# A change to a kernel

A Trainium2 kernel in raw Bass. Each change is traced through the code before it is run; then its result is given, and at the end why.

## The inputs

From the reference program:

~~~python
kernel_name = 'mk_gnn_resnorm_d4_gnn_r8_4a4dd9'
~~~

The reference program's inputs, by name, type and shape:

~~~text
x: float32 [6250, 128]
src: int32 [106250]
dst: int32 [106250]
edge_attr_64: float32 [106250, 64]
node_vec: float32 [6250]
L0_gnn_Wrel1: float32 [512, 128]
L0_gnn_brel1: float32 [512]
L0_gnn_Wroot1: float32 [512, 128]
L0_gnn_g1: float32 [512]
L0_gnn_b1: float32 [512]
L0_gnn_Wrel2: float32 [512, 512]
L0_gnn_brel2: float32 [512]
L0_gnn_Wroot2: float32 [512, 512]
L0_gnn_g2: float32 [512]
L0_gnn_b2: float32 [512]
L0_gnn_Wcls: float32 [128, 512]
L0_gnn_bcls: float32 [128]
L1_gnn_W1: float32 [128, 128]
L1_gnn_b1: float32 [128]
L1_gnn_W2: float32 [128, 128]
L3_gnn_Wl: float32 [128, 128]
L3_gnn_bl: float32 [128]
L3_gnn_Wr: float32 [128, 128]
L3_gnn_br: float32 [128]
L3_gnn_We: float32 [64, 128]
L3_gnn_att: float32 [4, 32]
L3_gnn_bias_out: float32 [128]
L3_gnn_gn_weight: float32 [128]
L3_gnn_gn_bias: float32 [128]
L3_gnn_gn_mean_scale: float32 [128]
~~~

## The kernel

This version passes the check below. Parts that the changes do not touch are left out, as marked.

~~~python
import concourse.bass as bass
from concourse import mybir
from contextlib import ExitStack
F32 = mybir.dt.float32
BF16 = mybir.dt.bfloat16
I32 = mybir.dt.int32
ALU = mybir.AluOpType
ACT = mybir.ActivationFunctionType
AX = mybir.AxisListType
N = 6250
E = 106250
F = 128
DH = 512
DE = 64
HEADS = 4
C = F // HEADS
FN = F + 1
FH = F + HEADS
P = 128
# ... lines 20 to 25 left out
U = 16
GS = 4
NG = U // GS
# ... lines 29 to 39 left out
FX = F + 2 * HEADS + DE
# ... lines 41 to 46 left out
W = 2 * F + 1
# ... lines 48 to 55 left out
class Memory:
    def __init__(self, nc, ctx):
        self.nc, self.ctx, self.sems = nc, ctx, []
# ... lines 59 to 63 left out
    def sb(self, name, shape, dt=F32):
        return self.ctx.enter_context(self.nc.sbuf_tensor(name, shape, dt))
    def bank(self, name):
        return self.ctx.enter_context(self.nc.psum_tensor(name, [P, 512], F32))
# ... lines 68 to 74 left out
def prepare(nc, g, a):
    with ExitStack() as ctx:
# ... lines 77 to 102 left out
        start_ps = m.bank("start_ps")
        tr_ps = [m.bank(f"tr_ps{i}") for i in range(2)]
# ... lines 105 to 123 left out
        with nc.Block() as block:
# ... lines 125 to 185 left out
            def _(s):
# ... lines 187 to 198 left out
                s.dma_start(g.T[:, :], g.trow[0:SPX].unsqueeze(0)).then_inc(s_Tl, 16)
# ... lines 200 to 216 left out
            def _(v):
# ... lines 218 to 234 left out
                for T in range(1, NT):
                    link(v.tensor_scalar(less[:, :], dst_f[:, :], float(T * P), 0.0, ALU.is_lt, ALU.add,
                                         accum_out=cnt[:, T - 1:T]))
# ... lines 238 to 243 left out
                for b in range(KB):
                    col = slice(b, b + 1)
# ... lines 246 to 279 left out
def max_pass(nc, g, tag, table, acc, clear=False):
    with ExitStack() as ctx:
        m = Memory(nc, ctx)
        ring = m.sb(f"ring{tag}", [P, U, W])
# ... lines 284 to 293 left out
        hotT = m.sb(f"hotT{tag}", [P, 2, GS * P], BF16)
# ... lines 295 to 300 left out
        msgT = [m.bank(f"msgT{tag}{i}") for i in range(2)]
        runT = [m.bank(f"runT{tag}{i}") for i in range(2)]
        sel = [m.bank(f"sel{tag}{i}") for i in range(2)]
        where = [m.bank(f"where{tag}{i}") for i in range(2)]
# ... lines 305 to 328 left out
        with nc.Block() as block:
            @block.gpsimd
            def _(p):
                if clear:
                    p.memset(zero[:, :], 0.0).then_inc(s_zero, 1)
                def body(it):
                    for k in range(U):
# ... lines 336 to 342 left out
                        p.indirect_dma_start(out=ring[:, k, :], out_offset=None, in_=table,
# ... lines 344 to 362 left out
            def _(s):
# ... lines 364 to 371 left out
                def places(turn, G, q):
# ... lines 373 to 381 left out
                    s.activation(hotT[:, q % 2, :], apart[:, :], ACT.Relu, scale=-1.0, bias=1.0).then_inc(s_hotT, 1)
# ... lines 383 to 386 left out
                def body(it):
                    for q in range(NG):
# ... lines 389 to 393 left out
                        for k in range(GS):
                            ins = s.activation(sgn[:, q % 2, k, :], ring[:, q * GS + k, F:2 * F], ACT.Copy,
# ... lines 396 to 405 left out
            def _(t):
# ... lines 407 to 428 left out
                def positions(G, q):
                    t.load(regs, g.T[0:1, bass.ds(G * GS, GS)])
                    T = [t.snap(r, min_val=0, max_val=NT - 1) for r in regs]
                    wait(t, s_hotT, G + 1)
                    wait(t, s_c, (G - 2) * NCH + 1)
                    for k in range(GS):
                        ins = t.matmul(where[q % 2][:, 3 * k:3 * k + 3], hotT[:, q % 2, k * P:(k + 1) * P],
                                       g.pos3.rearrange("p t i -> p (t i)")[:, bass.ds(T[k] * 3, 3)], start=True, stop=True)
# ... lines 437 to 453 left out
            def _(v):
# ... lines 455 to 463 left out
                def load_tiles(G):
                    v.load(aregs, g.T[0:1, bass.ds(G * GS, GS)])
# ... lines 466 to 474 left out
                def add(G, q, k, T):
# ... lines 476 to 478 left out
                    to = acc[:, bass.ds(T[k] * P, P)]
                    v.tensor_tensor(to, to, sel[q % 2][:, k * P:(k + 1) * P], ALU.add).then_inc(s_acc, 1)
                def message(G, q, k):
# ... lines 482 to 485 left out
                    ins = v.scalar_tensor_tensor(
                        out=msg[:, q % 2, k, :], in0=ring[:, q * GS + k, 0:F], scalar=w2[:, q % 2, k:k + 1],
# ... lines 488 to 490 left out
                def step(it, q, last=0):
# ... lines 492 to 494 left out
                    at = lambda lag: (G - lag, (q - lag) % NG)
                    new, adds, msgs = on(0), on(4), on(1)
                    if adds:
                        A = [v.snap(r, min_val=0, max_val=NT - 1) for r in aregs]
                        for k in range(GS):
                            add(*at(4), k, A)
# ... lines 501 to 504 left out
                    if on(2):
                        scan(*at(2), it if q >= 2 else it - 1, ((q - 2) % NG) // 2)
                    if on(3):
                        load_tiles(G - 3)
                    if new:
# ... lines 510 to 515 left out
                        poss = ring[:, q * GS:(q + 1) * GS, 2 * F]
# ... lines 517 to 523 left out
                    if msgs:
                        message(*at(1), 0)
                        message(*at(1), 1)
# ... lines 527 to 529 left out
                    if msgs:
                        message(*at(1), 2)
                        message(*at(1), 3)
# ... lines 533 to 551 left out
        self.eng, self.sem, self.base, self.per, self.n = eng, sem, it * per, per, 0
# ... lines 553 to 576 left out
HT = -(-ET // NTP)
def layer0(nc, g, a, tag, first, second):
    with ExitStack() as ctx:
        m = Memory(nc, ctx)
        KD = DH // P
        sb = lambda name, shape: m.sb(name + tag, shape)
# ... lines 583 to 600 left out
        tr = [m.bank(f"tr{tag}{j}") for j in range(2)]
        big = [m.bank(f"big{tag}{j}") for j in range(2)]
        small = [m.bank(f"small{tag}{j}") for j in range(2)]
        s_w = m.sem("s_w" + tag)
# ... lines 605 to 628 left out
        with nc.Block() as block:
            @block.sync
            def _(s):
                for to, of in loads:
                    s.dma_start(to, of).then_inc(s_w, 16)
                def body(it):
                    for j in range(2):
                        T = it * 2 + j
                        if first:
                            act.wait(s, it, "h1T", j)
                            s.dma_start(g.hT[bass.ds(T * P, P), :], hT[0][:, j, :]).then_inc(s_store[j], 16)
                            act.wait(s, it, "hr", j)
                            for q in range(KD):
                                s.dma_start(g.hq[q][bass.ds(T * P, P), 0:F], hr[:, j, q * F:(q + 1) * F]
                                            ).then_inc(s_store[j], 16)
                        if second:
                            if not isinstance(it, int):
                                pe.wait(s, it - 1, "h2", j)
                            s.dma_start(hT[0][:, j, :], g.hT[bass.ds(T * P, P), :]).then_inc(s_load[j], 16)
                            s.dma_start(agg2[:, j, :].rearrange("p (q n) -> p q n", q=KD),
                                        g.agg2[:, :, bass.ds(T * P, P)].rearrange("q p n -> p q n")
# ... lines 650 to 698 left out
            def _(t):
                t.wait_ge(s_w, 16 * len(loads))
# ... lines 701 to 753 left out
            def _(v):
                v.wait_ge(s_w, 16 * len(loads))
# ... lines 756 to 811 left out
def first_layer(nc, g, a):
# ... lines 813 to 815 left out
    with ExitStack() as ctx:
# ... lines 817 to 834 left out
        tr = [m.bank(f"trb{j}") for j in range(2)]
        big = [m.bank(f"bigb{j}") for j in range(2)]
        small = [m.bank(f"smallb{j}") for j in range(2)]
        s_w, s_chain, s_go = m.sem("s_wb"), m.sem("s_chainb"), m.sem("s_gob")
# ... lines 839 to 855 left out
        with nc.Block() as block:
# ... lines 857 to 868 left out
            def _(s):
                for to, of in loads:
                    s.dma_start(to, of).then_inc(s_w, 16)
# ... lines 872 to 881 left out
            def _(s):
                s.wait_ge(s_w, 16 * len(loads))
# ... lines 884 to 921 left out
            def _(t):
                t.wait_ge(s_w, 16 * len(loads))
# ... lines 924 to 973 left out
            def _(v):
                v.wait_ge(s_w, 16 * len(loads))
                def body(it):
                    ch = Chain(v, s_chain, it, LINKS)
                    counted = [0]
                    def count(n):
                        for c in range(counted[0], counted[0] + n):
# ... lines 981 to 990 left out
                            if k == HT - 1:
# ... lines 992 to 994 left out
                                at = bass.ds((it * 2 + i) * HT, HT)
# ... lines 996 to 998 left out
                                v.tensor_tensor(move[:, :], move[:, :], g.other[:, at], ALU.bitwise_and).then_inc(s_cv, 1)
                                v.wait_ge(s_cv, (it * 2 + i) * 4 + 3)
                                v.tensor_tensor(place[:, i, :], g.place[:, at], move[:, :], ALU.bitwise_xor).then_inc(s_cv, 1)
# ... lines 1002 to 1074 left out
def all_have_equal(nc, g):
    CH = 512
    chunks = [(lo, min(CH, N - lo)) for lo in range(0, N, CH)]
    with ExitStack() as ctx:
# ... lines 1079 to 1083 left out
        shown = [m.bank(f"shown{i}") for i in range(2)]
# ... lines 1085 to 1107 left out
def sum_pass(nc, g, tag, table, acc):
    with ExitStack() as ctx:
        m = Memory(nc, ctx)
        ring = m.sb(f"ring{tag}", [P, U, FN])
        idx = m.sb(f"idx{tag}", [P, U], I32)
        hot = m.sb(f"hot{tag}", [P, NG, GS, P])
        sel = [[m.bank(f"sel{tag}{i}{j}") for j in range(2)] for i in range(2)]
# ... lines 1115 to 1119 left out
        with nc.Block() as block:
            @block.gpsimd
            def _(p):
                p.memset(ring[:, :, :], 1.0).then_inc(s_one, 1)
                p.wait_ge(s_one, 1)
                def body(it):
                    for k in range(U):
# ... lines 1127 to 1133 left out
                        p.indirect_dma_start(out=ring[:, k, 0:F], out_offset=None, in_=table,
# ... lines 1135 to 1138 left out
            def _(t):
                t.wait_ge(s_one, 1)
                def body(it):
                    for q in range(NG):
# ... lines 1143 to 1146 left out
                        for k in range(GS):
                            ins = t.matmul(sel[q % 2][k // 2][:, (k % 2) * FN:(k % 2 + 1) * FN], hot[:, q, k, :],
                                           ring[:, q * GS + k, :], start=True, stop=True)
# ... lines 1150 to 1152 left out
            def _(v):
# ... lines 1154 to 1160 left out
                def add(G, q):
                    v.load(regs, g.T[0:1, bass.ds(G * GS, GS)])
                    T = [v.snap(r, min_val=0, max_val=NT - 1) for r in regs]
                    wait(v, s_sel, G + 1)
                    for k in range(GS):
                        wait(v, s_acc, G * GS + k)
                        to = acc[:, bass.ds(T[k] * FN, FN)]
# ... lines 1168 to 1201 left out
def scatter_pass(nc, g):
    HP = U * P // 2
    with ExitStack() as ctx:
# ... lines 1205 to 1208 left out
        hotT = m.sb("hotT2", [P, 2, GS * P])
        same = m.sb("same2", [P, 2, GS, P])
# ... lines 1211 to 1213 left out
        before = m.sb("before2", [P, GS])
# ... lines 1215 to 1219 left out
        vps = [m.bank(f"vps2{i}") for i in range(2)]
        sps = [m.bank(f"sps2{i}") for i in range(2)]
# ... lines 1222 to 1235 left out
        with nc.Block() as block:
# ... lines 1237 to 1263 left out
            def _(s):
# ... lines 1265 to 1267 left out
                def body(it):
                    for h in range(2):
                        if not isinstance(it, int):
                            s.wait_ge(s_same, it * NG - NG + 2 * h + 2)
                        at = bass.ds(it * (U * P) + h * HP, HP)
                        s.dma_start(dstb[:, h, :], g.drelflat[at].partition_broadcast(P)).then_inc(s_b[h], 16)
                        s.dma_start(srcb[:, h, :], g.srcflat[at].partition_broadcast(P)).then_inc(s_b[h], 16)
# ... lines 1275 to 1292 left out
            def _(t):
# ... lines 1294 to 1302 left out
                def body(it):
                    for q in range(NG):
                        G = it * NG + q
                        t.load(regs, g.T[0:1, bass.ds(G * GS, GS)])
                        T = [t.snap(r, min_val=0, max_val=NT - 1) for r in regs]
                        wait(t, s_hot, G + 1)
                        wait(t, s_vc, G - 1)
                        for k in range(GS):
                            ins = t.matmul(vps[q % 2][:, k * F:(k + 1) * F], hotT[:, q % 2, k * P:(k + 1) * P],
                                           g.xflat[:, bass.ds(T[k] * F, F)], start=True, stop=True)
# ... lines 1313 to 1318 left out
            def _(v):
# ... lines 1320 to 1322 left out
                def body(it):
                    for q in range(NG):
# ... lines 1325 to 1330 left out
                        v.tensor_scalar(hotT[:, q % 2, :], dstb[:, h, off:off + GS * P], g.iota_p[:, :], None,
# ... lines 1332 to 1373 left out
def dense_tables(nc, g, a):
    with ExitStack() as ctx:
# ... lines 1376 to 1389 left out
        first, after = m.sb("first_t", [P, KB]), m.sb("after_t", [P, KB])
# ... lines 1391 to 1393 left out
        tr = [m.bank(f"trt{i}") for i in range(2)]
        badp = m.bank("badp")
# ... lines 1396 to 1494 left out
def dense_sum(nc, g):
# ... lines 1496 to 1500 left out
    with ExitStack() as ctx:
# ... lines 1502 to 1510 left out
        ps = [m.bank(f"pss{i}") for i in range(BANKS)]
# ... lines 1512 to 1516 left out
        with nc.Block() as block:
# ... lines 1518 to 1525 left out
            def _(t):
                t.wait_ge(s_x, SPLIT)
                def tile(S, b, k):
                    wait(t, s_add, S - BANKS + 1)
                    for T in range(NT):
                        ins = t.matmul(ps[b * WC + k][:, 0:3 * F + 1], mat[:, b, T, k * P:(k + 1) * P],
                                       x3[:, T, 0:3 * F + 1], start=T == 0, stop=T == NT - 1)
# ... lines 1533 to 1552 left out
            def _(v):
# ... lines 1554 to 1560 left out
                for c in range(NT // part):
                    at = slice(c * part, (c + 1) * part)
                    r = rest[:, c % 2, :, :]
                    hi, mid, lo = (x3[:, at, i * F:(i + 1) * F] for i in range(3))
                    link(v.tensor_copy(hi, x2[:, at, :]))
                    v.wait_ge(s_x, n)
                    link(v.tensor_tensor(r, x2[:, at, :], hi, ALU.subtract))
# ... lines 1568 to 1611 left out
def dense_pass(nc, g):
# ... lines 1613 to 1616 left out
    with ExitStack() as ctx:
# ... lines 1618 to 1622 left out
        ps = [m.bank(f"psd{i}") for i in range(4)]
        s_x, s_ld, s_pe, s_add = m.sem("s_xd"), [m.sem(f"s_ldd{i}") for i in range(2)], m.sem("s_ped"), m.sem("s_addd")
        tmp = m.sb("tmpd", [P, 4, F])
        with nc.Block() as block:
# ... lines 1627 to 1645 left out
            def _(t):
                t.wait_ge(s_x, 4 * NT // part)
                def tile(S, b, k):
                    wait(t, s_add, S - 3)
                    for T in range(NT):
                        ins = t.matmul(ps[k][:, 0:3 * F], mat[:, b, T, k * P:(k + 1) * P],
                                       x3[:, T, :, :].rearrange("p i f -> p (i f)"), start=T == 0, stop=T == NT - 1)
# ... lines 1653 to 1662 left out
            def _(v):
# ... lines 1664 to 1668 left out
                for c in range(NT // part):
                    at = slice(c * part, (c + 1) * part)
                    r = rest[:, c % 2, :, :]
                    link(v.tensor_copy(x3[:, at, 0, :], g.x[:, at, :]))
                    v.wait_ge(s_x, n)
                    link(v.tensor_tensor(r, g.x[:, at, :], x3[:, at, 0, :], ALU.subtract))
                    v.wait_ge(s_x, n)
                    link(v.tensor_copy(x3[:, at, 1, :], r))
                    v.wait_ge(s_x, n)
                    link(v.tensor_tensor(x3[:, at, 2, :], r, x3[:, at, 1, :], ALU.subtract))
# ... lines 1679 to 1705 left out
def layer3_nodes(nc, g, a):
    with ExitStack() as ctx:
# ... lines 1708 to 1713 left out
        tr = [m.bank(f"tr3{j}") for j in range(2)]
        lr = [m.bank(f"lr3{j}") for j in range(2)]
        s_w = m.sem("s_w3")
# ... lines 1717 to 1720 left out
        with nc.Block() as block:
            @block.sync
            def _(s):
                for c, (w, b) in enumerate((("L3_gnn_Wl", "L3_gnn_bl"), ("L3_gnn_Wr", "L3_gnn_br"))):
                    s.dma_start(wlr[:, c, :], a[w][:, :]).then_inc(s_w, 16)
                    s.dma_start(bias[:, c, :], a[b].partition_broadcast(P)).then_inc(s_w, 16)
# ... lines 1727 to 1736 left out
            @block.scalar
            def _(s):
                def body(it):
                    for j in range(2):
                        if not isinstance(it, int):
                            pe.wait(s, it - 1, "xT", j)
                        s.activation(xs[:, j, :], g.xflat[:, bass.ds((it * 2 + j) * F, F)], ACT.Copy).then_inc(act.sem, 1)
                    for j in range(2):
                        pe.wait(s, it, "xT", j)
                        s.activation(xT[:, j, :], tr[j][:, 0:P], ACT.Copy).then_inc(act.sem, 1)
                turns(s, body, HALF_TILES)
            @block.tensor
            def _(t):
                t.wait_ge(s_w, 64)
                def body(it):
                    for j in range(2):
                        act.wait(t, it, "xs", j)
                        t.transpose(tr[j][:, 0:P], xs[:, j, :], g.ident[:, :]).then_inc(pe.sem, 1)
                    for j in range(2):
                        act.wait(t, it, "xT", j)
                        if not isinstance(it, int):
                            dve.wait(t, it - 1, "xr", j)
                        t.matmul(lr[j][:, 0:2 * F], xT[:, j, :], wlr[:, :, :].rearrange("p c f -> p (c f)"),
                                 start=True, stop=True).then_inc(pe.sem, 1)
                turns(t, body, HALF_TILES)
            @block.vector
            def _(v):
                v.wait_ge(s_w, 64)
                def part(it, j, i):
                    return g.xr3[:, bass.ds((it * 2 + j) * 3 * F + i * F, F)]
                def body(it):
                    J = range(2)
                    for j in J:
                        pe.wait(v, it, "lr", j)
                        if not isinstance(it, int):
                            v.wait_ge(s_store[j], it * 32)
                        v.tensor_tensor(xl[:, j, :], lr[j][:, 0:F], bias[:, 0, :], ALU.add).then_inc(dve.sem, 1)
                    for j in J:
                        v.tensor_tensor(xr[:, j, :], lr[j][:, F:2 * F], bias[:, 1, :], ALU.add).then_inc(dve.sem, 1)
                    for j in J:
                        dve.wait(v, it, "xr", j)
                        v.tensor_copy(part(it, j, 0), xr[:, j, :]).then_inc(dve.sem, 1)
                    for j in J:
                        dve.wait(v, it, "hi", j)
                        v.tensor_tensor(rest[:, j, :], xr[:, j, :], part(it, j, 0), ALU.subtract).then_inc(dve.sem, 1)
                    for j in J:
                        dve.wait(v, it, "rest", j)
                        v.tensor_copy(part(it, j, 1), rest[:, j, :]).then_inc(dve.sem, 1)
                    for j in J:
                        dve.wait(v, it, "mid", j)
                        v.tensor_tensor(part(it, j, 2), rest[:, j, :], part(it, j, 1), ALU.subtract).then_inc(dve.sem, 1)
                turns(v, body, HALF_TILES)
def score_pass(nc, g, a):
    HP = 2 * GS * P
    with ExitStack() as ctx:
        m = Memory(nc, ctx)
# ... lines 1793 to 1799 stand in the diff
        leaky = m.sb("leaky3", [P, 2, GS * F])
        weighted = m.sb("weighted3", [P, 2, GS * F])
        nodes = m.sb("minus_p3", [P, 1])
        zps = [m.bank(f"zps3{i}") for i in range(2)]
        s_ini = m.sem("s_ini3")
        s_g = [m.sem(f"s_g3{i}") for i in range(NG)]
        s_b = [m.sem(f"s_b3{i}") for i in range(2)]
        s_ea = [m.sem(f"s_ea3{i}") for i in range(NG)]
        s_rows = [m.sem(f"s_rows3{i}") for i in range(NG)]
        s_apart = m.sem("s_apart3")
        s_hotT = m.sem("s_hotT3")
        s_z = m.sem("s_z3")
        s_zd = m.sem("s_zd3")
        s_lk = m.sem("s_lk3")
        s_w = m.sem("s_wt3")
        s_sc = m.sem("s_sc3")
        s_go = m.sem("s_go3")
        s_idx = m.sem("s_idx3")
        def slot(it, q):
            return it * (NG3 // NG) + q // NG
        with nc.Block() as block:
            @block.gpsimd
            def _(p):
                def body(it):
                    for q in range(NG3):
                        G, c = it * NG3 + q, q % NG
                        if q % NG == 0:
                            p.wait_ge(s_idx, it * 2 + q // NG + 1)
                            p.sem_inc(s_go, 1)
                        if not (isinstance(it, int) and q < NG):
                            p.wait_ge(s_zd, G - NG + 1)
                            p.sem_inc(s_go, 1)
                            p.wait_ge(s_rows[c], 16 * slot(it, q))
                            p.sem_inc(s_go, 1)
                        for k in range(GS):
                            p.indirect_dma_start(out=ring[:, c, k, :], out_offset=None, in_=g.xl_rows[0:N, :],
                                                 in_offset=bass.IndirectOffsetOnAxis(ap=idx[:, q * GS + k:q * GS + k + 1], axis=0)
                                                 ).then_inc(s_g[c], 16)
                turns(p, body, TURNS3)
            @block.sync
            def _(s):
                regs = [s.alloc_register(f"t3{j}") for j in range(GS)]
                def keep(it, q):
                    s.wait_ge(s_g[q % NG], 64 * (slot(it, q) + 1))
                    s.dma_start(g.rows[bass.ds((it * NG3 + q) * GS, GS), :, :].rearrange("k e f -> e k f"),
                                ring[:, q % NG, :, :]).then_inc(s_rows[q % NG], 16)
                def body(it):
                    first = isinstance(it, int)
                    for q in range(NG3):
                        G, c = it * NG3 + q, q % NG
                        if q % 2 == 0:
                            h = q // 2 % 2
                            wait(s, s_apart, G - 2)
                            s.dma_start(dstb[:, h, :], g.drelflat[bass.ds(G * (GS * P), HP)].partition_broadcast(P)
                                        ).then_inc(s_b[h], 16)
                        s.load(regs, g.t[0:1, bass.ds(G * GS, GS)])
# ... lines 1856 to 1862 stand in the diff
                turns(s, body, TURNS3)
                keep(TURNS3 - 1, NG3 - 1)
                for c in range(NG):
                    s.wait_ge(s_rows[c], 16 * TURNS3 * (NG3 // NG))
            @block.scalar
            def _(s):
                s.wait_ge(s_ini, 1)
                def body(it):
                    for q in range(NG3):
                        G, c = it * NG3 + q, q % 2
                        h, off = q // 2 % 2, (q % 2) * GS * P
                        if q % 2 == 0:
                            s.wait_ge(s_b[h], 16 * (it * (NG3 // 4) + q // 4 + 1))
                        wait(s, s_hotT, G)
                        s.activation(apartT[:, :], dstb[:, h, off:off + GS * P], ACT.Abs, bias=nodes[:, :]
                                     ).then_inc(s_apart, 1)
                        wait(s, s_z, G - 1)
                        wait(s, s_apart, G + 1)
                        s.activation(hotT[:, c, :], apartT[:, :], ACT.Relu, scale=-1.0, bias=1.0).then_inc(s_hotT, 1)
                turns(s, body, TURNS3)
            @block.tensor
            def _(t):
                regs = [t.alloc_register(f"v3{j}") for j in range(GS)]
                def body(it):
                    for q in range(NG3):
                        G, c, b = it * NG3 + q, q % NG, q % 2
                        t.load(regs, g.T[0:1, bass.ds(G * GS, GS)])
                        T = [t.snap(r, min_val=0, max_val=NT - 1) for r in regs]
# ... lines 1891 to 1902 stand in the diff
            def _(v):
                v.tensor_scalar(nodes[:, :], g.iota_p[:, :], -1.0, None, ALU.mult).then_inc(s_ini, 1)
                v.tensor_copy(idx[:, :], g.src_f[:, 0:U3]).then_inc(s_idx, 2)
                def next_indices(it, h):
                    v.tensor_copy(idx[:, h * U3 // 2:(h + 1) * U3 // 2],
                                  g.src_f[:, bass.ds((it + 1) * U3 + h * U3 // 2, U3 // 2)]).then_inc(s_idx, 1)
                def heads(it, q):
                    G = it * NG3 + q
                    wait(v, s_w, G + 1)
                    to = g.score[:, :].rearrange("p (c h j) -> p c h j", h=HEADS, j=BLK)[:, GS * q:GS * (q + 1), :, bass.ds(it, 1)]
                    v.tensor_reduce(to.rearrange("p c h o -> p c (h o)"),
                                    weighted[:, q % 2, :].rearrange("p (k h c) -> p k h c", h=HEADS, c=C), AX.X, ALU.add
                                    ).then_inc(s_sc, 1)
                def step(it, q, new=True):
                    G, c, b = it * NG3 + q, q % NG, q % 2
                    first = isinstance(it, int) and it == 0
                    old = not (first and q < 1)
                    if new:
                        wait(v, s_z, G + 1)
                        v.wait_ge(s_g[c], 64 * (slot(it, q) + 1))
                        wait(v, s_lk, G - 1)
                        v.tensor_tensor(z[:, b, :], zps[b][:, :], ring[:, c, :, :].rearrange("p k f -> p (k f)"), ALU.add
                                        ).then_inc(s_zd, 1)
                        if q % NG == NG - 1:
                            next_indices(it, q // NG)
                    if old:
                        heads(it if q else it - 1, (q - 1) % NG3)
                    if new:
                        wait(v, s_zd, G + 1)
                        wait(v, s_w, G - 1)
                        v.scalar_tensor_tensor(out=leaky[:, b, :], in0=z[:, b, :], scalar=0.2, in1=z[:, b, :],
                                               op0=ALU.mult, op1=ALU.max).then_inc(s_lk, 1)
                    if new:
                        wait(v, s_lk, G + 1)
                        wait(v, s_sc, G - 1)
                        v.tensor_tensor(weighted[:, b, :].rearrange("p (k f) -> p k f", k=GS),
                                        leaky[:, b, :].rearrange("p (k f) -> p k f", k=GS), bc_mid(g.att[:, :], GS),
                                        ALU.mult).then_inc(s_w, 1)
                def body(it):
                    for q in range(NG3):
                        step(it, q)
                turns(v, body, TURNS3)
                step(TURNS3, 0, False)
def segment_weights(nc, g):
    with ExitStack() as ctx:
        m = Memory(nc, ctx)
        reset = m.sb("reset6", [HJ, LEN + 1])
        early, late = m.sb("early6", [HJ, LEN]), m.sb("late6", [HJ, LEN])
        S = m.sb("S6", [HJ, LEN])
        run = m.sb("run6", [HJ, LEN])
        top = m.sb("top6", [HJ, LEN])
        four = m.sb("four6", [HJ, 4])
        row = m.sb("row6", [1, 4, HEADS, BLK])
        lim = m.sb("lim6", [1, 2, 2, HEADS, BLK])
        carry = m.sb("carry6", [1, 2, HEADS, BLK])
        bound = m.sb("bound6", [HJ, 2])
        inS = [m.bank(f"inS6{i}") for i in range(2)]
        outE = [m.bank(f"outE6{i}") for i in range(2)]
        outM = [m.bank(f"outM6{i}") for i in range(2)]
        small = m.bank("small6")
        s_rst, s_ini = m.sem("s_rst6"), m.sem("s_ini6")
        s_in, s_S = m.sem("s_in6"), m.sem("s_S6")
        s_v, s_four, s_carry = m.sem("s_v6"), m.sem("s_four6"), m.sem("s_carry6")
        s_fr = m.sem("s_fr6")
        s_ex = m.sem("s_ex6")
        s_out, s_keep, s_end = m.sem("s_out6"), m.sem("s_keep6"), m.sem("s_end6")
        Q = U3 // 4
        marks = {}
        exm = g.exm[:, :].rearrange("p (c s h j) -> p c s h j", s=2, h=HEADS, j=BLK)
        with nc.Block() as block:
            @block.vector
            def _(v):
                ch = Chain(v, s_v, 0, 0)
                ch.link(v.memset(reset[:, LEN:LEN + 1], -BIG))
                ch.link(v.memset(early[:, 0:1], BIG))
                ch.link(v.memset(late[:, LEN - 1:LEN], BIG))
                ch.link(v.memset(lim[:, :, :, :, :], -BIG))
                v.wait_ge(s_rst, 16 * HEADS)
                inner = reset[:, 1:LEN]
                ch.link(v.tensor_tensor_scan(early[:, 1:LEN], inner, inner, BIG, ALU.min, ALU.min))
                ch.link(v.tensor_tensor_scan(late[:, 0:LEN - 1][:, ::-1], inner[:, ::-1], inner[:, ::-1], BIG, ALU.min, ALU.min))
# ... lines 1984 to 1995 left out
                L, B = slice(0, BLK - 1), slice(1, BLK)
# ... lines 1997 to 2014 left out
                for b in range(Q):
                    part = slice(b * 4 * P, (b + 1) * 4 * P)
# ... lines 2017 to 2068 left out
def weighted_pass(nc, g, a):
    with ExitStack() as ctx:
# ... lines 2071 to 2074 left out
        ops = [[m.bank(f"ops4{i}{j}") for j in range(2)] for i in range(2)]
# ... lines 2076 to 2086 left out
        with nc.Block() as block:
# ... lines 2088 to 2144 left out
            def _(v):
# ... lines 2146 to 2148 left out
                def add(G, q):
                    v.load(regs, g.T[0:1, bass.ds(G * GS, GS)])
                    T = [v.snap(r, min_val=0, max_val=NT - 1) for r in regs]
                    wait(v, s_o, G + 1)
                    for k in range(GS):
                        wait(v, s_out, G * GS + k)
                        to = g.out[:, bass.ds(T[k] * FX, FX)]
# ... lines 2156 to 2168 left out
def node_tail(nc, g, a):
    GT = 4
# ... lines 2171 to 2173 left out
    with ExitStack() as ctx:
        m = Memory(nc, ctx)
        rdeg, none = m.sb("rdeg", [P, NTP]), m.sb("none", [P, NTP])
        lT = m.sb("lT", [DE, 2, GT * P])
# ... lines 2178 to 2184 left out
        tr = [m.bank(f"trl{j}") for j in range(2)]
        zp = [m.bank(f"zl{j}") for j in range(2)]
        mp, vp = m.bank("mpn"), m.bank("vpn")
# ... lines 2188 to 2202 left out
        with nc.Block() as block:
            @block.vector
            def _(v):
# ... lines 2206 to 2209 left out
                v.tensor_tensor(es, es, bc_last(rdeg[:, :], DE), ALU.mult).then_inc(s_es, 1)
# ... lines 2211 to 2217 left out
                for i, (lo, w) in enumerate(groups):
                    v.wait_ge(s_x0, i + 1)
                    v.wait_ge(s_zp, i + 1)
                    v.tensor_tensor(flat(zf, lo, w), zp[i % 2][:, 0:w * F], flat(g.xr, lo, w), ALU.add).then_inc(s_z, 1)
# ... lines 2222 to 2253 left out
                    v.tensor_tensor(flat(zf, lo, w), flat(zf, lo, w), part[:, i % 2, 0:w * F], ALU.add).then_inc(s_o, 1)
                def over_tiles(bank):
                    return bank[:, :].rearrange("p (k f) -> p f k", f=F)
                v.wait_ge(s_mp, 1)
                ch.link(v.tensor_reduce(total[:, :], over_tiles(mp), AX.X, ALU.add))
                ch.link(v.scalar_tensor_tensor(out=shift[:, :], in0=total[:, :], scalar=1.0 / N,
                                               in1=g.vec["bias_out"][:, :], op0=ALU.mult, op1=ALU.add))
                ch.link(v.tensor_tensor(shift[:, :], shift[:, :], g.vec["gn_mean_scale"][:, :], ALU.mult))
                ch.link(v.tensor_tensor(shift[:, :], shift[:, :], g.vec["bias_out"][:, :], ALU.subtract))
                for i, (lo, w) in enumerate(groups):
                    rows = flat(zf, lo, w).rearrange("p (t f) -> p t f", f=F)
                    v.wait_ge(s_o, i + 1)
                    v.tensor_tensor(rows, rows, bc_mid(shift[:, :], w), ALU.subtract).then_inc(s_dev, 1)
                v.wait_ge(s_vq, n)
                ch.link(v.tensor_reduce(total[:, :], over_tiles(vp), AX.X, ALU.add))
                ch.link(v.tensor_scalar(scale[:, :], total[:, :], 1.0 / N, EPS, ALU.mult, ALU.add))
                marks["gvar"] = ch.n
                v.wait_ge(s_groot, 1)
                ch.link(v.reciprocal(scale[:, :], scale[:, :]))
                ch.link(v.tensor_tensor(scale[:, :], scale[:, :], g.vec["gn_weight"][:, :], ALU.mult))
                def scaled(i):
                    lo, w = groups[i]
                    rows = flat(zf, lo, w).rearrange("p (t f) -> p t f", f=F)
                    v.wait_ge(s_dev, i + 1)
                    v.tensor_tensor(rows, rows, bc_mid(scale[:, :], w), ALU.mult).then_inc(s_sc, 1)
                def residual(i):
                    lo, w = groups[i]
                    v.wait_ge(s_gb, i + 1)
                    v.scalar_tensor_tensor(out=flat(g.xflat, lo, w), in0=flat(zf, lo, w), scalar=0.0,
                                           in1=flat(g.xflat, lo, w), op0=ALU.max, op1=ALU.add).then_inc(s_xr, 1)
                    v.wait_ge(s_xr, 2 * i + 1)
                    v.tensor_reduce(neg[:, lo:lo + w], g.x[:, lo:lo + w, :], AX.X, ALU.add).then_inc(s_xr, 1)
                    v.wait_ge(s_xr, 2 * i + 2)
                    v.tensor_scalar(neg[:, lo:lo + w], neg[:, lo:lo + w], -1.0 / F, None, ALU.mult).then_inc(s_neg, 1)
                def spread(i):
                    lo, w = groups[i]
                    v.wait_ge(s_var, i + 1)
                    v.tensor_scalar(var[:, lo:lo + w], var[:, lo:lo + w], 1.0 / F, EPS, ALU.mult, ALU.add).then_inc(s_ve, 1)
                def normal(i):
                    lo, w = groups[i]
                    v.wait_ge(s_root, i + 1)
                    v.reciprocal(root[:, lo:lo + w], root[:, lo:lo + w]).then_inc(s_rec, 1)
                    v.wait_ge(s_rec, i + 1)
                    for k in range(w):
                        T = lo + k
                        ins = v.tensor_scalar(flat(g.xflat, T, 1), flat(g.xflat, T, 1), neg[:, T:T + 1], root[:, T:T + 1],
                                              ALU.add, ALU.mult)
                    ins.then_inc(s_fin, 1)
                for i in range(n + 3):
                    for lag, stage in ((0, scaled), (1, residual), (2, spread), (3, normal)):
                        if 0 <= i - lag < n:
                            stage(i - lag)
            @block.tensor
            def _(t):
                def product(i):
                    lo, w = groups[i]
# ... lines 2310 to 2316 stand in the diff
                for i, (lo, w) in enumerate(groups):
                    wait(t, s_lT, i - 1)
                    for k in range(w):
                        ins = t.transpose(tr[i % 2][0:DE, k * P:(k + 1) * P], es[:, lo + k, :], g.ident[:, :])
                    ins.then_inc(s_tr, 1)
                    if i:
                        product(i - 1)
                product(n - 1)
                for i in range(n - 1):
                    t.wait_ge(s_o, i + 1)
                    t.matmul(mp[:, :], g.ones[:, :], flat(zf, *groups[i]), start=i == 0, stop=False)
                t.wait_ge(s_o, n)
                t.matmul(mp[:, 0:F], g.valid[:, :], flat(zf, NT - 1, 1), start=False, stop=True).then_inc(s_mp, 1)
                for i in range(n - 1):
                    t.wait_ge(s_sq, i + 1)
                    t.matmul(vp[:, :], g.ones[:, :], part[:, i % 2, :], start=i == 0, stop=False).then_inc(s_vq, 1)
                t.wait_ge(s_sq, n)
                t.matmul(vp[:, 0:F], g.valid[:, :], part[:, (n - 1) % 2, 0:F], start=False, stop=True).then_inc(s_vq, 1)
            @block.scalar
            def _(e):
                for i, (lo, w) in enumerate(groups):
                    e.wait_ge(s_tr, i + 1)
                    wait(e, s_zp, i - 1)
                    e.activation(lT[:, i % 2, 0:w * P], tr[i % 2][0:DE, 0:w * P], ACT.Copy).then_inc(s_lT, 1)
                e.wait_ge(s_c, marks["over"])
                e.activation(sl[:, :], sl[:, :], ACT.Exp).then_inc(s_e, 1)
                e.activation(top[:, :], top[:, :], ACT.Exp).then_inc(s_e, 1)
                for i, (lo, w) in enumerate(groups):
                    e.wait_ge(s_dev, i + 1)
                    wait(e, s_vq, i - 1)
                    e.activation(part[:, i % 2, 0:w * F], flat(zf, lo, w), ACT.Square).then_inc(s_sq, 1)
                e.wait_ge(s_c, marks["gvar"])
                e.activation(scale[:, :], scale[:, :], ACT.Sqrt).then_inc(s_groot, 1)
                def roots(i):
                    lo, w = groups[i]
                    e.wait_ge(s_ve, i + 1)
                    e.activation(root[:, lo:lo + w], var[:, lo:lo + w], ACT.Sqrt).then_inc(s_root, 1)
                for i, (lo, w) in enumerate(groups):
                    e.wait_ge(s_neg, i + 1)
                    for k in range(w):
                        T = lo + k
                        ins = e.activation(part[:, i % 2, k * F:(k + 1) * F], flat(g.xflat, T, 1), ACT.Square,
                                           bias=neg[:, T:T + 1], accum_out=var[:, T:T + 1])
                    ins.then_inc(s_var, 1)
                    if i:
                        roots(i - 1)
                roots(n - 1)
            @block.gpsimd
            def _(p):
                def sums(i):
                    lo, w = groups[i]
                    p.tensor_tensor(flat(g.xr, lo, w), flat(g.xr, lo, w), flat(g.xl, lo, w), ALU.add).then_inc(s_x0, 1)
                p.wait_ge(g.s_early, 16 * 6)
                sums(0)
                sums(1)
                for i, (lo, w) in enumerate(groups):
                    p.wait_ge(s_lk, i + 1)
                    at = lk[:, i % 2, 0:w * F].rearrange("p (t f) -> p t f", f=F)
                    p.tensor_tensor(at, at, bc_mid(g.att[:, :], w), ALU.mult).then_inc(s_at, 1)
                    if i + 2 < n:
                        sums(i + 2)
                p.wait_ge(s_c, marks["share"])
                for i, (lo, w) in enumerate(groups):
                    wait(p, s_o, i - 1)
                    p.tensor_tensor(byhead(part[:, i % 2, 0:w * F]), byhead(flat(g.xl, lo, w)),
                                    bc_last(sl[:, lo * HEADS:(lo + w) * HEADS], C), ALU.mult).then_inc(s_b, 1)
                for i, (lo, w) in enumerate(groups):
                    p.wait_ge(s_sc, i + 1)
                    rows = flat(zf, lo, w).rearrange("p (t f) -> p t f", f=F)
                    p.tensor_tensor(rows, rows, bc_mid(g.vec["gn_bias"][:, :], w), ALU.add).then_inc(s_gb, 1)
            @block.sync
            def _(s):
                for i, (lo, w) in enumerate(groups):
                    s.wait_ge(s_fin, i + 1)
                    if lo + w <= NT - 1:
                        s.dma_start(out[lo * P:(lo + w) * P, :].rearrange("(t p) f -> p t f", p=P),
                                    g.x[:, lo:lo + w, :]).then_inc(s_st, 16)
                    else:
                        s.dma_start(out[(NT - 1) * P:N, :], g.x[0:N - (NT - 1) * P, NT - 1, :]).then_inc(s_st, 16)
                s.wait_ge(s_st, 16 * n)
# ... lines 2397 to 2410 stand in the diff
            with ExitStack() as cs:
                ms = Memory(nc, cs)
                g.score = ms.sb("score", [P, U3 * HJ])
                with ExitStack() as cr:
                    g.xr3 = Memory(nc, cr).sb("xr3", [P, NTP * 3 * F], BF16)
                    layer3_nodes(nc, g, a)
                    score_pass(nc, g, a)
                segment_weights(nc, g)
            g.out = me.sb("out3", [P, NTP * FX])
            g.xl, g.xr = me.sb("xln", [P, NTP * F]), me.sb("xrn", [P, NTP * F])
            g.vec = {n: me.sb("v" + n, [P, F]) for n in ("bias_out", "gn_weight", "gn_bias", "gn_mean_scale")}
            g.s_early = me.sem("s_early")
            weighted_pass(nc, g, a)
            node_tail(nc, g, a)
class Shared:
    pass
def build(nc, a):
    g = Shared()
    dram = lambda name, shape, dt=F32: nc.dram_tensor(name, shape, dt).ap()
    g.ct = dram("edge_rows", (ET, 4 * P), I32)
    g.d0row = dram("resets", (SPX, P))
    g.drelrow = dram("dst_in_tile", (SPX, P))
    g.srcrow = dram("src_rows", (SPX, P))
    g.drelhalf = dram("dst_in_tile_bf16", (SPX, P), BF16)
    g.drelhalfflat = g.drelhalf.rearrange("k e -> (k e)")
    g.d0flat, g.drelflat, g.srcflat = (r.rearrange("k e -> (k e)") for r in (g.d0row, g.drelrow, g.srcrow))
    g.trow = dram("node_tile_of_step", (KB * P,), I32)
    g.erow = dram("edge_tile_of_step", (KB * P,), I32)
    g.xp = dram("x_sign_pos", (NP, W))
    g.hq = [dram(f"h_sign_pos{q}", (NP, W)) for q in range(DH // F)]
    g.hT = dram("h_transposed", (NP, DH))
    g.agg2 = dram("agg2", (DH // F, P, NP))
    g.x2 = dram("x2", (NP, F))
    g.sums = [dram(f"sums{c}", (NP + P, F)) for c in range(CHAINS)]
    g.M = dram("edge_counts", (TURNS * P, PITCH), BF16)
    g.keyrow = dram("edge_keys", (KB * P + 2, P))
    g.xl_rows = dram("xl_rows", (NP, F))
    g.xr_rows = dram("xr_rows", (NP, F))
    g.rows = dram("xl_of_steps", (SPX, P, F))
    with ExitStack() as ctx:
        ctx.enter_context(nc.allow_non_contiguous_dma(reason="columns of positions and node tiles, a few thousand words"))
        m = Memory(nc, ctx)
        g.src_f = m.sb("src_f", [P, KB * P + U3])
        g.drel = m.sb("drel", [P, KB * P])
        g.endf = m.sb("endf", [P, KB * P])
        g.T = m.sb("T", [1, SPX], I32)
        g.t = m.sb("t", [1, SPX], I32)
        g.iota_n = m.sb("iota_n", [P, P])
        g.iota_p = m.sb("iota_p", [P, 1])
        g.valid = m.sb("valid", [P, P])
        g.ones = m.sb("ones", [P, P])
        g.ident = m.sb("ident", [P, P])
        g.lack = m.sb("lack_i", [P, 1], I32)
        g.deg = m.sb("deg", [P, NTP])
        g.x = m.sb("x_nodes", [P, NTP, F])
# ... lines 2466 to 2476 left out
                g.earlier = m0.sb("earlier", [P, 2 * P])
# ... lines 2478 to 2505 left out
def kernel(**inputs):
# ... lines 2507 to 2513 left out
    for name, v in inputs.items():
        v = np.asarray(v)
        if name in transposed:
            v, name = v.T, transposed[name]
        if name == "edge_attr_64":
            rows = np.zeros((ET * P, DE), v.dtype)
            rows[:E] = v
            rows = rows.reshape(ET, P, DE)
            layouts = {"ea": rows, "eaT": rows.transpose(0, 2, 1)}
# ... lines 2523 to 2533 left out
~~~

## The check

Each version is built for the chip and then run in the instruction-level simulator with its race detector on. The run must end, and the outputs must be finite and agree with the reference within bounds. A version can fail by a data race, a semaphore race, a deadlock, NaN or inf, wrong values, a read of memory that it has not written, or a refusal by the build. The simulator fills memory that was never written with NaN and refuses most reads of bytes that still belong to an earlier tile.

## Change 1, to the kernel above

~~~diff
--- before.py
+++ after.py
@@ -1793,7 +1793,7 @@
         ring = m.sb("ring3", [P, NG, GS, F])
         idx = m.sb("idx3", [P, U3], I32)
         dstb = m.sb("dstb3", [P, 2, HP])
-        eaT = m.sb("eaT3", [DE, NG, GS, P])
+        eaT = m.sb("eaT3", [2 * DE, NG, GS // 2, P])
         apartT = m.sb("apartT3", [P, GS * P])
         hotT = m.sb("hotT3", [P, 2, GS * P], BF16)
         z = m.sb("z3", [P, 2, GS * F])
@@ -1856,7 +1856,7 @@
                         t = [s.snap(r, min_val=0, max_val=ET - 1) for r in regs]
                         wait(s, s_z, G - NG + 1)
                         for k in range(GS):
-                            s.dma_start(eaT[:, c, k, :], a["eaT"][bass.ds(t[k], 1), :, :].rearrange("o p w -> p (o w)")
+                            s.dma_start(eaT[k % 2 * DE:(k % 2 + 1) * DE, c, k // 2, :], a["eaT"][bass.ds(t[k], 1), :, :].rearrange("o p w -> p (o w)")
                                         ).then_inc(s_ea[c], 16)
                         if not (first and q < 1):
                             keep(it if q else it - 1, (q - 1) % NG3)
@@ -1891,12 +1891,17 @@
                         wait(t, s_zd, G - 1)
                         t.wait_ge(s_ea[c], 64 * (slot(it, q) + 1))
                         wait(t, s_hotT, G + 1)
+                        def hot_rows(k, i):
+                            return t.matmul(zps[b][:, k * F:(k + 1) * F], hotT[:, b, k * P:(k + 1) * P],
+                                            g.xr3[:, bass.ds(T[k] * (3 * F) + i * F, F)],
+                                            start=k == 0 and i == 0, stop=k == GS - 1 and i == 2)
+                        hot_rows(0, 0)
                         for k in range(GS):
-                            zk = zps[b][:, k * F:(k + 1) * F]
-                            for i in range(3):
-                                t.matmul(zk, hotT[:, b, k * P:(k + 1) * P], g.xr3[:, bass.ds(T[k] * (3 * F) + i * F, F)],
-                                         start=i == 0, stop=False)
-                            ins = t.matmul(zk, eaT[:, c, k, :], g.We[:, :], start=False, stop=True)
+                            at = slice(k % 2 * DE, (k % 2 + 1) * DE)
+                            t.matmul(zps[b][:, k * F:(k + 1) * F], eaT[at, c, k // 2, :], g.We[at, :], start=False, stop=False)
+                        for k in range(GS):
+                            for i in range(0 if k else 1, 3):
+                                ins = hot_rows(k, i)
                         ins.then_inc(s_z, 1)
                 turns(t, body, TURNS3)
             @block.vector
@@ -2310,7 +2315,7 @@
                     t.wait_ge(s_lT, i + 1)
                     wait(t, s_z, i - 1)
                     for k in range(w):
-                        ins = t.matmul(zp[i % 2][:, k * F:(k + 1) * F], lT[:, i % 2, k * P:(k + 1) * P], g.We[:, :],
+                        ins = t.matmul(zp[i % 2][:, k * F:(k + 1) * F], lT[:, i % 2, k * P:(k + 1) * P], g.We[0:DE, :],
                                        start=True, stop=True)
                     ins.then_inc(s_zp, 1)
                 t.wait_ge(s_es, 1)
@@ -2397,14 +2402,15 @@
 def layer3(nc, g, a):
     with ExitStack() as ctx:
         m = Memory(nc, ctx)
-        g.We, g.att = m.sb("We", [DE, F]), m.sb("att", [P, F])
+        g.We, g.att = m.sb("We", [2 * DE, F]), m.sb("att", [P, F])
         s_w = m.sem("s_we")
         with nc.Block() as block:
             @block.sync
             def _(s):
-                s.dma_start(g.We[:, :], a["L3_gnn_We"][:, :]).then_inc(s_w, 16)
+                for i in range(2):
+                    s.dma_start(g.We[i * DE:(i + 1) * DE, :], a["L3_gnn_We"][:, :]).then_inc(s_w, 16)
                 s.dma_start(g.att[:, :], a["L3_gnn_att"].rearrange("h c -> (h c)").partition_broadcast(P)).then_inc(s_w, 16)
-                s.wait_ge(s_w, 32)
+                s.wait_ge(s_w, 48)
         with ExitStack() as ce:
             me = Memory(nc, ce)
             g.exm = me.sb("exm", [P, U3 * 2 * HJ])
~~~

### Trace

1. The hunks, in order.
 - `eaT` goes from `[DE, NG, GS, P]` to `[2 * DE, NG, GS // 2, P]`, which is 128 partitions by 4 by 2 by 128 fp32.
 - The sync load of `eaT` now aims at partitions `k % 2 * DE` onward, column `k // 2`, on semaphore `s_ea[c]`.
 - The tensor body of `score_pass` is reordered: `hot_rows(0, 0)`, four `eaT` products, eleven further hot products, all into bank `zps[b]`, then `s_z`.
 - `node_tail` reads `g.We[0:DE, :]`.
 - `layer3` makes `g.We` 128 partitions, loads it twice, and waits for 48.

2. Space. `eaT` took 4*4*128*4 = 8192 bytes per partition and now takes 4*2*128*4 = 4096. `We` stays at 512 bytes per partition. Usage shrinks, so no sum is needed.

3. Who writes the new upper half of `g.We`? `for i in range(2)` writes partitions 0..63 and 64..127 from the same DRAM weights. Two increments of 16 plus one for `att` make 48, and `s.wait_ge(s_w, 48)` is the full total, so no partial sum can satisfy it. It stands at the end of that block, before `score_pass`, as the old wait for 32 did. Both halves are in place before use.

4. Where does `eaT` land for each k? k=0 goes to partitions 0..63, column 0; k=1 to 64..127, column 0; k=2 to 0..63, column 1; k=3 to 64..127, column 1. The four regions are disjoint and cover the slot. The source is one `[64, 128]` block, equal in shape to each destination, and dim 0 of the destination steps one partition per row. The reader uses `eaT[at, c, k // 2, :]` with the same `at`, so indices match for all four.

5. Are the load counts still right? Each group issues four DMAs of 16 on `s_ea[c]`, giving 64. For G=0 the wait is 64; for G=4, same c=0, it is 128. The loader's `wait(s, s_z, G - NG + 1)` holds the G=4 load until `s_z` reaches 1, which group 0's last matmul raises. The Trainium skill's TensorE page says MATMULs start and complete in program order, so the increment on k=3, i=2 covers the earlier `eaT` reads. This reuse is ordered.

6. Is accumulation right with a single start? `zps[b]` is one bank: 4 times 128 fp32 columns is 512. At G=0, `hot_rows(0, 0)` has start true and writes columns 0..127 on 128 partitions, clearing written bits of the entire bank in all four quadrants and setting those of columns 0..127. The `eaT` product for k=0 adds there. For k=1, columns 128..255 have clear bits, so it overwrites; k=2 and k=3 do likewise at 256 and 384. `range(0 if k else 1, 3)` gives i=1,2 for k=0 and i=0,1,2 otherwise, so 2+9 = 11 products, plus the first, is 12 hot products. None repeats or is missed. No later start clears the bits. At G=2 the same bank is cleared afresh, after `wait(t, s_zd, G - 1)` demands that group 0 was read by the vector engine. The arithmetic sums match the old ones apart from fp32 order.

7. Are the names in `hot_rows` bound correctly? It uses `b` and `T` of the current q and is called at once in the same iteration. `ins` ends as k=3, i=2, with `stop` true. The increment is attached to a matmul that exists.

8. Are the operands of the four short products legal? Both `eaT[at, ...]` and `g.We[at, :]` start at the same partition, 0 or 64, with 64 rows, fp32 on both sides. Output columns are 128 wide, on all 128 partitions. Starts at 0 and 64 are permitted row positions, so the instruction itself is acceptable.

9. What does the new adjacency do on the array? Sequence for G=0: `hot_rows(0, 0)`, rows 0..127; then k=0 rows 0..63; k=1 rows 64..127; k=2 rows 0..63; k=3 rows 64..127; then hot rows again, all 128. Formerly every 64-row product used rows 0..63 and had full 128-row products on both sides. Now k=0 and k=1 occupy disjoint row tiles and are direct neighbours, with no full-height product and no semaphore wait between them. The same holds for k=1 and k=2, and for k=2 and k=3.

10. Can those neighbours overlap? The skill's TensorE page states that matmuls slicing distinct partition groups run concurrently, with starts about 4 ns apart. Program order of starts and completions does not keep their streams apart in time. Both write `zps[b]`, the same 2 KiB bank and the same four quadrants: k=0 at columns 0..127, k=1 at 128..255.

11. Do disjoint columns rescue this? The skill's PSUM page says different row tiles may not access one bank at the same time and that software must synchronise them. Two TensorE writes from different row tiles of one tiling mode into one bank and quadrant were measured to raise the collision error at four or more fp32 columns per matmul. Here each writes 128 columns, and collisions go by bank and quadrant, not by address. The printed lines put nothing between the two instructions: `s_z` is incremented only at the end, and the waits on `s_zd`, `s_ea` and `s_hotT` all precede the first product. The conflict stays open in every group, starting with G=0.

12. `node_tail`: `lT` has 64 partitions, and `g.We[0:DE, :]` has 64, starting at 0. These match, and every short product there uses rows 0..63. Other uses of `g.We` in left-out lines cannot be judged.

13. Weighing. Loads, counts, accumulation bits, shapes and space all close. What remains is the pair of row tiles writing one bank back to back, met in the first group of `score_pass` on every trip. The sums themselves would be right under in-order execution, so a checker that models only queue order among TensorE writes would let it through; that is the main doubt. The forecast is a PSUM bank conflict between the `eaT` products for k=0 and k=1.

Verdict before the run: it fails with a data race (chance of passing: 32 in 100).

### Result

The version failed with a data race.

~~~text
PsumBankConflict: PSUM bank conflict (core 0): PE WRITE(zps30) and the earlier PE WRITE(zps30) both use PSUM bank 0, partitions 0-31, and nothing orders them: the earlier instruction is PE instruction #9681 and engine PE is only synchronized with PE instructions through #9679. PSUM collision: two Tensor Engine matmuls from different row tiles (stationary operands at SBUF partitions 0 and 64, tiling mode 64x128) write the same PSUM bank quadrant (partitions 0-127 and 0-127) without ordering. The PE array runs different row tiles of one tiling mode concurrently; on trn2 this is NRT error 1004 (PSUM_COLLISION) at 4 or more fp32 columns per matmul and silently wrong sums at 1-2 columns.
Prior Instruction I-17084 :  PE Matmult out=[dt.float32@zps30_set:[[512, 128], [1, 128]]] in=[dt.float32@We_set:[[128, 64], [1, 128]], dt.float32@eaT3_set:[[1024, 64], [1, 128]]] start_tensor_calc=False stop_tensor_calc=False tile_size=(64, 128) tile_position=(0, 0) 
Current Instruction I-17085 :  PE Matmult out=[dt.float32@zps30_set+128:[[512, 128], [1, 128]]] in=[dt.float32@We_set+8192:[[128, 64], [1, 128]], dt.float32@eaT3_set+65536:[[1024, 64], [1, 128]]] start_tensor_calc=False stop_tensor_calc=False tile_size=(64, 128) tile_position=(64, 0) 
~~~

## Trying a fix

Steps 9 to 11 found it: I-17084 is the k=0 product at partition 0, I-17085 the k=1 product at 64 (`zps30_set+128`), both in `zps30`. A bank per row tile keeps products adjacent; printed banks leave room. `node_tail` stays at row 0.

~~~diff
--- before.py
+++ after.py
@@ -1801,5 +1801,5 @@
         weighted = m.sb("weighted3", [P, 2, GS * F])
         nodes = m.sb("minus_p3", [P, 1])
-        zps = [m.bank(f"zps3{i}") for i in range(2)]
+        zps = [[m.bank(f"zps3{i}{j}") for j in range(2)] for i in range(2)]
         s_ini = m.sem("s_ini3")
         s_g = [m.sem(f"s_g3{i}") for i in range(NG)]
@@ -1893,13 +1893,14 @@
                         wait(t, s_hotT, G + 1)
                         def hot_rows(k, i):
-                            return t.matmul(zps[b][:, k * F:(k + 1) * F], hotT[:, b, k * P:(k + 1) * P],
+                            return t.matmul(zps[b][k % 2][:, k // 2 * F:(k // 2 + 1) * F], hotT[:, b, k * P:(k + 1) * P],
                                             g.xr3[:, bass.ds(T[k] * (3 * F) + i * F, F)],
-                                            start=k == 0 and i == 0, stop=k == GS - 1 and i == 2)
+                                            start=k < 2 and i == 0, stop=k >= GS - 2 and i == 2)
                         hot_rows(0, 0)
+                        hot_rows(1, 0)
                         for k in range(GS):
                             at = slice(k % 2 * DE, (k % 2 + 1) * DE)
-                            t.matmul(zps[b][:, k * F:(k + 1) * F], eaT[at, c, k // 2, :], g.We[at, :], start=False, stop=False)
+                            t.matmul(zps[b][k % 2][:, k // 2 * F:(k // 2 + 1) * F], eaT[at, c, k // 2, :], g.We[at, :], start=False, stop=False)
                         for k in range(GS):
-                            for i in range(0 if k else 1, 3):
+                            for i in range(1 if k < 2 else 0, 3):
                                 ins = hot_rows(k, i)
                         ins.then_inc(s_z, 1)
@@ -1927,6 +1928,9 @@
                         v.wait_ge(s_g[c], 64 * (slot(it, q) + 1))
                         wait(v, s_lk, G - 1)
-                        v.tensor_tensor(z[:, b, :], zps[b][:, :], ring[:, c, :, :].rearrange("p k f -> p (k f)"), ALU.add
-                                        ).then_inc(s_zd, 1)
+                        for j in range(2):
+                            ins = v.tensor_tensor(z[:, b, :].rearrange("p (k j f) -> p j k f", j=2, f=F)[:, j, :, :],
+                                                  zps[b][j][:, 0:2 * F].rearrange("p (k f) -> p k f", f=F),
+                                                  ring[:, c, :, :].rearrange("p (k j) f -> p j k f", j=2)[:, j, :, :], ALU.add)
+                        ins.then_inc(s_zd, 1)
                         if q % NG == NG - 1:
                             next_indices(it, q // NG)
~~~

Each bank now meets one short row tile plus full-height products, so neighbouring short products never share a bank. Four banks fit in eight. Each bank gets one start; 2 + 10 makes 12 hot products. The vector engine adds twice but raises `s_zd` once, on the second add, so counts hold. Risks are the strided views, that single increment covering both adds, and columns first written without a start. Chance of passing: 80 in 100.

The patched version passed the check.

The pass confirms that a bank per row tile removes the conflict, and that two starts per group and one `s_zd` increment after both adds suffice in the simulator; the patched version was not run on a chip. No run tested these parts singly. The patch cures the fault and keeps the packing and the adjacent short products. It costs two more PSUM banks and a second vector add per group.

## Why change 1 failed

The rule is the one that step 11 names: different row tiles of one tiling mode may not write one bank and quadrant unordered, and separate columns do not help. In `score_pass` of the passing kernel each 64-row product used rows 0..63, so no second row tile existed there. A chip would meet the fault too: error 1004 was measured for such pairs at four or more fp32 columns per matmul. This kernel itself was not run on one.

The trace in hindsight. Steps 9 to 11 decided it and hold. The fault is the one that step 13 forecast. Recounted: `eaT` 8192 to 4096 bytes, `s_w` 48, 12 hot and 4 `eaT` products per group, `s_ea` 64 then 128.

Step 13's doubt, that the checker might model only queue order, is settled: it does not take queue order as an order between different row tiles of one tiling mode. Step 6 argued from a single start; with two banks the patched version needs one start in each, and the pass bears out its reading of the written bits. Step 12 left other uses of `g.We` in omitted lines open; the patched version, which keeps the 128-partition `We`, shows no fault there in the simulator. No second fault was named.

To carry over. When short-contraction matmuls use different row tiles, check whether any two of them that nothing orders write the same PSUM bank and quadrant. Within one tiling mode, disjoint columns and queue order do not protect them; a bank for each row tile does, and so does synchronisation between the two, such as a semaphore wait.
